# A change to a kernel

A Trainium2 kernel in raw Bass. Each change is traced through the code before it is run; then its result is given, and at the end why.

## The inputs

From the reference program:

~~~python
kernel_name = 'mk_seq_preln_d2_jaxref_r4_cd4da0'
~~~

The reference program's inputs, by name, type and shape:

~~~text
L0_attn_x: float32 [8, 1024, 256]
L0_attn_w_qkv: float32 [768, 256]
L0_attn_w_o: float32 [256, 256]
L0_attn_ln1_g: float32 [256]
L0_attn_ln1_b: float32 [256]
L0_attn_ln2_g: float32 [256]
L0_attn_ln2_b: float32 [256]
L0_attn_mlp_w1: float32 [1024, 256]
L0_attn_mlp_b1: float32 [1024]
L0_attn_mlp_w2: float32 [256, 1024]
L0_attn_mlp_b2: float32 [256]
L0_ffn_W_r: float32 [256, 256]
L0_ffn_W_k: float32 [256, 256]
L0_ffn_W_v: float32 [256, 256]
L0_ffn_mu_r: float32 [256]
L0_ffn_mu_k: float32 [256]
L1_attn_in_proj_w: float32 [1024, 256]
L1_attn_conv_w: float32 [512, 1, 4]
L1_attn_x_proj_w: float32 [96, 512]
L1_attn_dt_proj_w: float32 [512, 64]
L1_attn_dt_proj_b: float32 [512]
L1_attn_A_log: float32 [512, 16]
L1_attn_D: float32 [512]
L1_attn_out_proj_w: float32 [256, 512]
L1_ffn_Wr: float32 [256, 8]
L1_ffn_br: float32 [8]
L1_ffn_W1: float32 [8, 256, 1024]
L1_ffn_b1: float32 [8, 1024]
L1_ffn_W2: float32 [8, 1024, 256]
L1_ffn_b2: float32 [8, 256]
~~~

## The kernel

This version passes the check below. Parts that the changes do not touch are left out, as marked.

~~~python
from contextlib import ExitStack
import concourse.bass as bass
from concourse import mybir
ALU = mybir.AluOpType
ACT = mybir.ActivationFunctionType
AX = mybir.AxisListType
F32 = mybir.dt.float32
BF16 = mybir.dt.bfloat16
U32 = mybir.dt.uint32
P = 128
CREDIT = 4
class Flag:
    def __init__(self, nc, ctx, name, step=1):
        self.sem = ctx.enter_context(nc.semaphore(name))
        self.step = step
        self.count = {"prologue": 0, "body": 0, "epilogue": 0}
    def value(self, place, at):
        part, k = place
        k += CREDIT
        if part != "prologue":
            k += self.count["prologue"]
        if part == "epilogue":
            k += self.count["body"] * at["rounds"]
        if part == "body":
            return (at["round"] * self.count["body"] + k) * self.step
        return k * self.step
def but(n, flag):
    return flag, n
class Queue:
    def __init__(self, program, passed, hold_each=False):
        self.program = program
        self.passed = passed
        self.hold_each = hold_each
        self.items = {"prologue": [], "body": [], "epilogue": []}
    def wait(self, *flags):
        part = self.program.part
        for f in flags:
            f, back = f if isinstance(f, tuple) else (f, 0)
            self.items[part].append(("wait", f, (part, f.count[part] - back)))
    def do(self, fn, signal=None, apart=False):
        part = self.program.part
        if apart and self.items[part] and self.items[part][-1][0] == "wait":
            self.items[part].append(("hold", None, None))
        self.items[part].append(("do", fn, signal))
        if signal is not None:
            signal.count[part] += 1
    def emit(self, eng, part, at):
        waited = {}
        for kind, a, b in self.items[part]:
# ... lines 50 to 57 left out
            else:
                ins = a(eng, at)
                if b is not None:
                    ins.then_inc(b.sem, b.step)
class Program:
    def __init__(self, passed):
        self.part = "prologue"
        self.pe, self.act, self.dve, self.pool = (Queue(self, passed[n]) for n in range(4))
        self.sp = Queue(self, passed[4], hold_each=True)
def interleave(long, short, long_cost, short_cost):
    done_long = done_short = 0.0
    short_left = short is not None
    for cost in long:
        done_long += cost
        while short_left and done_short / short_cost < done_long / long_cost:
            c = next(short, None)
            if c is None:
                short_left = False
            else:
                done_short += c
    if short_left:
        for _ in short:
            pass
def build_block_stack(nc, d):
    BATCH, SEQ, D = d["x"].shape
    KD = D // P
    GT = 4
    G = GT * P
    GROUPS = SEQ // G
    HEADS, HD = 16, 16
    WINDOW = 128
    FF = d["mlp_w1T"].shape[1]
    KF = FF // P
    ED = d["out_wT"].shape[0]
    KE = ED // P
    NS = d["A_log"].shape[1]
    RANK = d["dt_wT"].shape[0]
    TAPS = d["conv_w"].shape[1]
    EXPERTS, _, MFF = d["W1"].shape
    KM = MFF // P
    EPS = 1e-5
    MASKED = -1e30
    QSCALE = float(HD) ** -0.5
    PAIRS = HEADS // 2
    H = G // 2
    CB = 4
    RING, LAG = 4, 2
    ATT = 2.2
    MIDDLE_US, BACK_US, TAIL_US = 42.0, 17.0, 60.0
    SUM_AT = 1
    FRONT_US, SCAN_US = 150.0, 96.0
    assert WINDOW == P and SEQ % G == 0 and HD == 16
    with ExitStack() as ctx:
        def sb(name, shape, dt=F32):
            return ctx.enter_context(nc.sbuf_tensor(name, shape, dt))
        def flag(name, step=1):
            f = Flag(nc, ctx, name, step)
            flags.append(f)
            return f
        flags = []
        banks = [ctx.enter_context(nc.psum_tensor(f"bank{i}", [P, 512], F32)) for i in range(8)]
        filled = [flag(f"filled{i}") for i in range(8)]
        drained = [flag(f"drained{i}") for i in range(8)]
        w_qkv = sb("w_qkv", [P, KD, 3 * D])
        w_o = sb("w_o", [P, KD, D])
        w_1 = sb("w_1", [P, KD, FF])
        w_2 = sb("w_2", [P, KF, D])
        w_r = sb("w_r", [P, KD, D])
        w_k = sb("w_k", [P, KD, D])
        w_v = sb("w_v", [P, KD, D])
        w_in = sb("w_in", [P, KD, 2 * ED])
        w_x = sb("w_x", [P, KE, RANK + 2 * NS])
        w_dt = sb("w_dt", [RANK, ED])
        w_out = sb("w_out", [P, KE, D])
# ... lines 132 to 135 left out
        conv_diag = sb("conv_diag", [P, KE, TAPS, P])
        a_neg = sb("a_neg", [P, KE, NS])
        b2_rows = sb("b2_rows", [P, D])
        ident = sb("ident", [P, P])
        ident_bf = sb("ident_bf", [P, P], BF16)
        band = sb("band", [P, 2, 2, P], BF16)
# ... lines 142 to 152 left out
        assert at_col <= 64
        x_in = sb("x_in", [P, GT, D])
        y = sb("y", [P, GT, D])
        z = sb("z", [P, GT, D])
        ao = z[:, :, :].rearrange("p t c -> p (t c)").rearrange("p (r a k t) -> p r a k t", r=2, a=2, k=KD)
        x1 = sb("x1", [P, GROUPS, GT, D])
        stats = sb("stats", [P, GT, 6])
        mean_var = sb("mean_var", [P, GT, 2])
# ... lines 161 to 179 left out
        xc = sb("xc", [P, KE, G])
        dbc = sb("dbc", [RANK + 2 * NS, G])
        delta = sb("delta", [P, KE, G])
        u = sb("u", [P, KE, G])
        state = sb("state", [P, NS, KE])
        region_s = sb("region_s", [P, 4 * KE * H])
        bx = region_s[:, 0:2 * KE * H].rearrange("p (r e t) -> p r e t", r=2, e=KE)
        hc = region_s[:, 2 * KE * H:4 * KE * H].rearrange("p (r e t) -> p r e t", r=2, e=KE)
        xpT = region_s[:, 0:KE * (TAPS - 1 + G)].rearrange("p (e t) -> p e t", e=KE)
        c_rows = sb("c_rows", [P, 2, CB, H])
        decay = sb("decay", [P, RING, 2, H])
        x3 = sb("x3", [P, GROUPS, GT, D])
        y4T = sb("y4T", [P, KD, SEQ])
        sums = sb("sums", [P, GROUPS, KD])
        mean = sb("mean", [P, KD])
        scores = sb("scores", [1, 8])
# ... lines 196 to 199 left out
        c_dram = nc.dram_tensor("c_rows_dram", (NS, G), F32, kind="Internal").ap()
        s_w = ctx.enter_context(nc.semaphore("weights_landed"))
        s_pool = ctx.enter_context(nc.semaphore("gpsimd_constants"))
        s_diag = ctx.enter_context(nc.semaphore("conv_diag_built"))
        s_act = ctx.enter_context(nc.semaphore("a_neg_built"))
        s_chain = ctx.enter_context(nc.semaphore("constants_step"))
        s_dve = ctx.enter_context(nc.semaphore("vector_constants"))
        x_landed = flag("x_landed", 16)
        c_stored = flag("c_stored", 16)
        c_landed = [flag(f"c_landed{i}", 16) for i in range(2)]
# ... lines 210 to 212 left out
        f = {n: flag(n) for n in (
            "ln_stats", "ln_rstd", "ln_out", "carry_in",
            "neg_max_ready", "q_own_ready", "rden_ready", "rden_wide_ready",
            "aT_ready", "y1_ready", "base_sum", "base_ready", "x1_ready",
            "last_ready", "front_zero", "diff_ready", "mix_ready", "k_sq", "gated", "x2_ready",
            "xp_ready", "tail_ready", "xc_ready", "sp_in", "sp_exp", "sp_ln", "u_ready",
            "bx_ready", "h_used", "decay_ready", "h_ready", "hc_ready", "hc_used", "state_ready", "yd_ready", "yg_ready",
            "mean_sum", "mean_ready", "max_ready", "pick_ready", "out_ready")}
        pg = Program([ctx.enter_context(nc.semaphore(f"held{n}")) for n in range(5)])
        pe, act, dve, pool, sp = pg.pe, pg.act, pg.dve, pg.pool, pg.sp
        x_view = d["x"].rearrange("b (g t p) c -> (b g) p t c", g=GROUPS, p=P)
        out_view = d["out"].rearrange("b (g t p) c -> (b g) p t c", g=GROUPS, p=P)
        def flat(ap):
            return ap.rearrange("p t c -> p (t c)")
        def normalize(src, dst, ready, free=(), readers=(0, 1, 2, 3)):
            dve.wait(ready, f["ln_stats"], f["ln_rstd"])
            for t in range(GT):
                dve.do(lambda e, at, t=t: e.bn_stats(stats[:, t, :], src[:, t, :]),
                       signal=f["ln_stats"] if t == GT - 1 else None)
            dve.wait(f["ln_stats"])
            for t in range(GT):
                dve.do(lambda e, at, t=t: e.bn_aggr(mean_var[:, t, :], stats[:, t, :]), apart=True,
                       signal=f["ln_stats"] if t == GT - 1 else None)
            pool.wait(f["ln_stats"], f["ln_out"])
            pool.do(lambda e, at: e.tensor_scalar(rstd[:, :], mean_var[:, :, 1], EPS, None, ALU.add),
                    apart=True, signal=f["ln_rstd"])
            pool.wait(f["ln_rstd"])
            pool.do(lambda e, at: e.tensor_tensor(rstd[:, :], rstd[:, :], power[:, :], ALU.pow),
                    signal=f["ln_rstd"])
            yield 3
            dve.wait(f["ln_rstd"], *(filled[b] for b in readers), *free)
            for t in range(GT):
                dve.do(lambda e, at, t=t: e.tensor_scalar(
                    dst[:, t, :], src[:, t, :], mean_var[:, t, 0:1], rstd[:, t:t + 1],
                    ALU.subtract, ALU.mult), signal=f["ln_out"] if t == GT - 1 else None)
        def transposed(src, pair, evacuate):
            pe.wait(f["ln_out"])
            for c in range(KD):
                bank = pair[c]
                pe.wait(drained[bank])
                for t in range(GT):
                    pe.do(lambda e, at, t=t, c=c, bank=bank: e.transpose(
                        banks[bank][:, t * P:(t + 1) * P], src[:, t, c * P:(c + 1) * P], ident[:, :]),
                        signal=filled[bank] if t == GT - 1 else None)
            for c in range(KD):
                act.wait(filled[pair[c]])
                act.do(evacuate(c, banks[pair[c]]), signal=drained[pair[c]])
        def product_T(bank, lhsT, rhs, parts, rows=P):
            pe.wait(drained[bank])
            for i in range(parts):
                pe.do(lambda e, at, i=i: e.matmul(banks[bank][0:rows, :], lhsT(i), rhs(i),
                                                  start=(i == 0), stop=(i == parts - 1)),
                      signal=filled[bank] if i == parts - 1 else None)
        def product_rows(bank, n, srcT, weight, parts, bias=None):
            pe.wait(drained[bank])
            for j in range(2):
                t = 2 * n + j
                for i in range(parts):
                    pe.do(lambda e, at, i=i, j=j, t=t: e.matmul(
                        banks[bank][:, j * D:(j + 1) * D], srcT(i, slice(t * P, (t + 1) * P)), weight(i),
                        start=(i == 0), stop=(i == parts - 1 and bias is None)),
                        signal=filled[bank] if (j == 1 and i == parts - 1 and bias is None) else None)
                if bias is not None:
                    pe.do(lambda e, at, j=j: e.matmul(
                        banks[bank][:, j * D:(j + 1) * D], ones_row[:, :], bias, start=False, stop=True),
                        signal=filled[bank] if j == 1 else None)
        def tiles(t, n):
            return flat(t[:, 2 * n:2 * n + 2, :])
        ROWS_B, Y = (4, 5), (6, 7)
        LOW, DT = 2, (3, 0, 1, 6)
        TAIL = (4, 5)
        def front(s, g, prefetch):
            qT = x1[:, g, :, :].rearrange("p t c -> p (t c)").rearrange("p (k t) -> p k t", k=KD)
            yield from normalize(x_in, y, x_landed, [f["base_ready"]])
            yield 3
            yield from normalize(y, z, f["ln_out"], [f["x2_ready"]])
            yield 3
            transposed(z, (0, 1), lambda c, bank: lambda e, at: e.activation(
                nT[:, c, 1:1 + G], bank[:, :], ACT.Identity, bias=col["ln1_b"][:, c:c + 1],
                scale=col["ln1_g"][:, c:c + 1]))
            pool.wait(*filled[0:4], drained[3])
            if g == 0:
                pool.do(lambda e, at: e.memset(kT[:, :, 0:WINDOW], 0.0), apart=True)
                pool.do(lambda e, at: e.memset(v_pad[:, 0, :, :, :, :], 0.0), signal=f["carry_in"])
            else:
                pool.do(lambda e, at: e.tensor_copy(kT[:, :, 0:WINDOW], kT[:, :, G:G + WINDOW]), apart=True)
                pool.do(lambda e, at: e.tensor_copy(v_pad[:, 0, :, :, :, :], v_pad[:, GT, :, :, :, :]),
                        signal=f["carry_in"])
            yield 4
            pe.wait(drained[0], drained[1])
            for m in range(2 * KD):
                bank = (2, 3, 0, 1)[m]
                product_T(bank, lambda i, m=m: w_qkv[:, i, m * P:(m + 1) * P],
                          lambda i: nT[:, i, 1:1 + G], KD)
                if m < KD:
                    act.wait(filled[bank], f["x2_ready"], *(drained[0:4] if m == 0 else ()))
                    act.do(lambda e, at, m=m, bank=bank: e.activation(
                        qT[:, m, :], banks[bank][:, :], ACT.Copy, scale=QSCALE), signal=drained[bank])
                else:
                    dve.wait(filled[bank], f["carry_in"])
                    dve.do(lambda e, at, m=m, bank=bank: e.tensor_copy(
# ... lines 314 to 326 left out
            def own_channels(c, k):
                pool.wait(filled[0], filled[1], drained[2 + k])
                pool.do(lambda e, at: e.tensor_tensor(
                    q_own[:, k, :, :],
                    qT[:, k:k + 1, c * P:(c + 1) * P].broadcast_to([P, 8, P]),
                    col["own"].rearrange("p (h o) -> p h o", o=1).broadcast_to([P, 8, P]), ALU.mult),
                    signal=f["q_own_ready"])
            work = [(c, p) for c in range(GT) for p in range(PAIRS)]
            pe.wait(*drained[0:4])
            def scores_of(n):
# ... lines 337 to 339 left out
                if p % 4 == 0:
                    pe.wait(f["q_own_ready"])
                mask = band_first if (g == 0 and c == 0) else band
                pe.wait(drained[bank])
                pe.do(lambda e, at: e.matmul(banks[bank][:, :], ident_bf[:, :],
# ... lines 345 to 353 left out
                dve.do(lambda e, at: e.tensor_reduce(
                    neg_max[:, 2 * p:2 * p + 2], banks[bank][:, :].rearrange("p (a k) -> p a k", a=2),
                    AX.X, ALU.max, negate=True), signal=f["neg_max_ready"])
                act.wait(f["neg_max_ready"], but(RING - LAG, filled[2]))
                for par in range(2):
                    h = 2 * p + par
# ... lines 360 to 363 left out
            def turn(n):
                bank, r = 2, n % RING
                pe.wait(drained[bank], drained[n % 2])
                for par in range(2):
                    for half in range(2):
                        pe.do(lambda e, at, par=par, half=half: e.transpose(
                            banks[bank][:, (2 * par + half) * P:(2 * par + half + 1) * P],
                            prob[:, r, par, half * P:(half + 1) * P], ident[:, :]),
                            signal=filled[bank] if par and half else None)
                act.wait(filled[bank])
                act.do(lambda e, at: e.activation(
                    flat(probT[:, n % 2, :, :]), banks[bank][:, :], ACT.Copy), signal=drained[bank])
            def values_of(n):
                c, p = work[n]
# ... lines 378 to 388 left out
                if p == PAIRS - 1:
                    pe.wait(f["rden_wide_ready"])
                    for k in range(KD):
                        pe.do(lambda e, at, k=k: e.matmul(
                            banks[bank][:, (KD + k) * P:(KD + k + 1) * P],
                            rden_wide[:, k * P:(k + 1) * P],
                            ident[:, :], start=True, stop=True), signal=filled[bank] if k == KD - 1 else None)
                    act.wait(filled[bank], f["aT_ready"])
                    act.do(lambda e, at: e.activation(ao[:, c % 2, :, :, :], banks[bank][:, :].rearrange(
# ... lines 398 to 402 left out
            own_channels(0, 0)
            for n in range(len(work) + LAG + 1):
                if n > LAG:
                    values_of(n - LAG - 1)
                if n and n % PAIRS == 0:
                    c = n // PAIRS - 1
                    dve.wait(drained[(n - 1) % 2], f["rden_wide_ready"])
# ... lines 410 to 412 left out
                    pool.do(lambda e, at: e.tensor_copy(
                        rden_wide[:, :].rearrange("p (h d) -> p h d", d=HD),
                        rden[:, :].rearrange("p (h o) -> p h o", o=1).broadcast_to([P, HEADS, HD])),
                        apart=True, signal=f["rden_wide_ready"])
                if LAG <= n < len(work) + LAG:
                    turn(n - LAG)
                if n < len(work):
                    scores_of(n)
                if n % 4 == 0 and n + 4 < len(work):
                    c, p = work[n + 4]
                    own_channels(c, p // 4)
                yield ATT
            pe.wait(f["aT_ready"])
            for n in range(GT // 2):
                bank = n
                product_rows(bank, n, lambda i, t: aT[:, i, t], lambda i: w_o[:, i, :], KD)
                dve.wait(filled[bank], f["ln_out"])
                dve.do(lambda e, at, n=n, bank=bank: e.tensor_tensor(
                    tiles(y, n), banks[bank][:, :], tiles(y, n), ALU.add), signal=drained[bank])
            yield 3
            dve.wait(drained[0], drained[1])
# ... lines 434 to 466 left out
            for n in range(GT // 2):
                bank = n
                product_rows(bank, n, lambda i, t: hT[:, i, t], lambda i: w_2[:, i, :], KF)
                dve.wait(filled[bank], f["base_ready"])
                dve.do(lambda e, at, n=n, bank=bank: e.tensor_tensor(
                    tiles(x1[:, g, :, :], n), banks[bank][:, :], tiles(x1[:, g, :, :], n), ALU.add),
# ... lines 473 to 489 left out
            for a, mu in ((1, "mu_k"), (0, "mu_r")):
                for k in range(KD):
                    dve.do(lambda e, at, a=a, mu=mu, k=k: e.scalar_tensor_tensor(
                        out=mixT[:, a, k, :], in0=diff[:, k, :], scalar=col[mu][:, k:k + 1],
                        in1=nT[:, k, 0:G], op0=ALU.mult, op1=ALU.add), signal=f["mix_ready"])
            yield 8
            pe.wait(but(2, f["mix_ready"]))
            for m in range(KD):
                bank = 2 + m
# ... lines 499 to 516 left out
            for n in range(GT // 2):
# ... lines 518 to 520 left out
                dve.do(lambda e, at, n=n, bank=bank: e.scalar_tensor_tensor(
                    out=tiles(z, n), in0=tiles(z, n), scalar=1.0, in1=banks[bank][:, :],
                    op0=ALU.add, op1=ALU.mult), signal=drained[bank])
            for n in range(GT // 2):
                dve.wait(drained[2 + n])
                dve.do(lambda e, at, n=n: e.scalar_tensor_tensor(
                    out=tiles(x1[:, g, :, :], n), in0=tiles(z, n), scalar=0.5,
                    in1=tiles(x1[:, g, :, :], n), op0=ALU.mult, op1=ALU.add), signal=f["x2_ready"])
            yield 3
            yield from normalize(x1[:, g, :, :], z, f["x2_ready"], [f["diff_ready"], f["mix_ready"]])
            yield 3
            transposed(z, (0, 1), lambda c, bank: lambda e, at: e.activation(
                nT[:, c, 1:1 + G], bank[:, :], ACT.Copy))
            yield 3
        def middle(g):
            dve.wait(f["hc_used"], f["tail_ready"], f["hc_ready"])
            if g == 0:
                dve.do(lambda e, at: e.memset(xpT[:, :, 0:TAPS - 1], 0.0), signal=f["xp_ready"])
# ... lines 539 to 571 left out
            pe.wait(drained[0], drained[1], drained[6], drained[7])
            product_T(LOW, lambda i: w_x[:, i, :], lambda i: xc[:, i, :], KE, rows=RANK + 2 * NS)
            act.wait(filled[LOW], c_stored)
            act.do(lambda e, at: e.activation(dbc[:, :], banks[LOW][0:RANK + 2 * NS, :], ACT.Copy),
                   signal=drained[LOW])
            yield 4
            sp.wait(drained[LOW], *c_landed)
            sp.do(lambda e, at: e.dma_start(c_dram, dbc[RANK + NS:RANK + 2 * NS, :]), signal=c_stored)
            sp.wait(c_stored)
            load_c(0)
            pe.wait(drained[LOW])
            for m in range(KE):
# ... lines 584 to 586 left out
                dve.do(lambda e, at, m=m, bank=bank: e.tensor_scalar(
                    delta[:, m, :], banks[bank][:, :], col["dt_b"][:, m:m + 1], 40.0, ALU.add, ALU.min),
                    signal=f["sp_in"])
                yield 1
# ... lines 591 to 597 left out
            for m in range(KE):
                bank = DT[m]
                dve.wait(but(KE - 1 - m, f["sp_ln"]))
                dve.do(lambda e, at, m=m, bank=bank: e.scalar_tensor_tensor(
                    out=delta[:, m, :], in0=banks[bank][:, :], scalar=col["dt_b"][:, m:m + 1],
                    in1=delta[:, m, :], op0=ALU.add, op1=ALU.max), signal=drained[bank])
            for m in range(KE):
                dve.wait(drained[DT[m]])
                dve.do(lambda e, at, m=m: e.tensor_tensor(
                    u[:, m, :], delta[:, m, :], xc[:, m, :], ALU.mult), signal=f["u_ready"])
            yield 4
        def load_c(block):
            half, n0 = divmod(block, NS // CB)
            sp.wait(f["h_used"])
            sp.do(lambda e, at: e.dma_start(
                c_rows[:, block % 2, :, :],
                c_dram[n0 * CB:(n0 + 1) * CB, half * H:(half + 1) * H].rearrange(
                    "(o n) t -> o n t", o=1).broadcast_to([P, CB, H])), signal=c_landed[block % 2])
        def scan(g):
            steps = [(half, n, part) for half in range(2) for n in range(NS) for part in range(2)]
            def place(k):
                half, n, part = steps[k]
                return half, n, part, slice(2 * part, 2 * part + 2), slice(half * H, (half + 1) * H)
            def rows_b(i):
                half, n, _, _, ts = place(2 * i)
                bank = ROWS_B[i % 2]
                sel = ident[0:RANK + 2 * NS, RANK + n:RANK + n + 1].broadcast_to([RANK + 2 * NS, P])
                pe.wait(drained[bank])
                pe.do(lambda e, at: e.matmul(banks[bank][:, 0:H], sel, dbc[:, ts],
                                             start=True, stop=True), signal=filled[bank])
            def states_behind(k):
                return 0 if k < 2 or (g == GROUPS - 1 and k >= NS * 2) else 1
            def times_b(k):
                half, n, part, es, ts = place(k)
                bank = ROWS_B[k // 2 % 2]
                dve.wait(filled[bank], f["u_ready"], but(2 if k > 1 else 0, f["h_used"]),
                         but(states_behind(k), f["state_ready"]), f["tail_ready"])
                dve.do(lambda e, at: e.tensor_tensor(
                    bx[:, k // 2 % 2, es, :], u[:, es, ts],
                    banks[bank][:, 0:H].rearrange("p (o t) -> p o t", o=1).broadcast_to([P, 2, H]),
                    ALU.mult), signal=drained[bank] if part else f["bx_ready"])
            def decays(k):
                half, n, part, es, ts = place(k)
                act.wait(f["u_ready"], but(1 if k > 3 else 0, f["h_ready"]))
                for j in range(2):
                    act.do(lambda e, at, j=j: e.activation(
                        decay[:, k % RING, j, :], delta[:, 2 * part + j, ts], ACT.Exp,
                        scale=a_neg[:, 2 * part + j, n:n + 1]), signal=f["decay_ready"] if j else None)
            def run_h(k):
                half, n, part, es, ts = place(k)
                first = g == 0 and half == 0
                dve.wait(but(min(2, len(steps) - 1 - k), f["decay_ready"]), but(states_behind(k), f["state_ready"]))
                if part == 0 or k == len(steps) - 1:
                    dve.wait(f["bx_ready"], drained[ROWS_B[0]], drained[ROWS_B[1]])
                for j in range(2):
                    m = 2 * part + j
                    dve.do(lambda e, at, j=j, m=m: e.tensor_tensor_scan(
                        bx[:, k // 2 % 2, m, :], decay[:, k % RING, j, :], bx[:, k // 2 % 2, m, :],
                        0.0 if first else state[:, n, m:m + 1], ALU.mult, ALU.add),
                        signal=f["h_ready"] if j else None)
            def times_c(k):
                half, n, part, es, ts = place(k)
                i = k // 2
                pool.wait(f["h_ready"], f["hc_ready"], c_landed[i // CB % 2])
                if n % 2:
                    pool.wait(f["hc_used"])
                pool.do(lambda e, at: e.tensor_tensor(
                    hc[:, n % 2, es, :], bx[:, i % 2, es, :],
                    c_rows[:, (i // CB) % 2, i % CB:i % CB + 1, :].broadcast_to([P, 2, H]), ALU.mult),
                    signal=f["h_used"])
                if n % 2 and part:
                    pool.wait(f["h_used"])
                    for half_e in range(2):
                        es2 = slice(2 * half_e, 2 * half_e + 2)
                        pool.do(lambda e, at, es2=es2: e.tensor_tensor(
                            hc[:, 1, es2, :], hc[:, 0, es2, :], hc[:, 1, es2, :], ALU.add),
                            signal=f["hc_ready"])
            def keep_state(k):
                half, n, part, es, ts = place(k)
                if not (g == GROUPS - 1 and half == 1):
                    act.wait(f["h_ready"])
                    act.do(lambda e, at: e.activation(
                        state[:, n, es], bx[:, k // 2 % 2, es, H - 1], ACT.Copy), signal=f["state_ready"])
            def sum_n(n):
                pe.wait(f["hc_ready"])
                for part in range(2):
                    bank = Y[part]
                    if n == 1:
                        pe.wait(drained[bank])
                    pe.do(lambda e, at, part=part, bank=bank: e.matmul(
                        banks[bank][:, :], ident[:, :], flat(hc[:, 1, 2 * part:2 * part + 2, :]),
                        start=(n == 1), stop=(n == NS - 1)), signal=f["hc_used"])
            def gate(half):
                ts = slice(half * H, (half + 1) * H)
                for m in range(KE):
                    bank, j = Y[m // 2], m % 2
                    dve.wait(f["hc_used"])
                    dve.do(lambda e, at, m=m, bank=bank, j=j: e.scalar_tensor_tensor(
                        out=xc[:, m, ts], in0=xc[:, m, ts], scalar=col["D"][:, m:m + 1],
                        in1=banks[bank][:, j * H:(j + 1) * H], op0=ALU.mult, op1=ALU.add),
                        signal=drained[bank] if j else None)
                dve.wait(drained[Y[0]], drained[Y[1]], f["decay_ready"])
                dve.do(lambda e, at: e.tensor_tensor(
                    delta[:, :, ts], xc[:, :, ts], zs[:, :, ts], ALU.mult), signal=f["yg_ready"])
            pe.wait(drained[LOW])
            for i in range(2):
                rows_b(i)
            for k in range(2):
                decays(k)
            times_b(0)
            for k in range(len(steps) + 1 + SUM_AT):
                if k < len(steps):
                    if k % (2 * CB) == 0 and k // (2 * CB) + 1 < 2 * NS // CB:
                        load_c(k // (2 * CB) + 1)
                    if k + 2 < len(steps):
                        decays(k + 2)
                    if k + 1 < len(steps):
                        times_b(k + 1)
                    run_h(k)
                if 0 < k <= len(steps):
                    keep_state(k - 1)
                if k < len(steps):
                    times_c(k)
                    if k % 2 == 0 and k and k // 2 + 1 < 2 * NS:
                        rows_b(k // 2 + 1)
                if k >= 4 and k % 4 == SUM_AT:
                    sum_n((k - SUM_AT) // 2 % NS - 1 if (k - SUM_AT) // 2 % NS else NS - 1)
                if k > 4 and k % (2 * NS) == SUM_AT:
                    gate((k - SUM_AT) // (2 * NS) - 1)
                yield 1.5
        def back(g):
            pe.wait(f["yg_ready"])
            for n in range(GT // 2):
                bank = TAIL[n]
                product_rows(bank, n, lambda i, t: delta[:, i, t], lambda i: w_out[:, i, :], KE)
                dve.wait(filled[bank], out_stored)
                dve.do(lambda e, at, n=n, bank=bank: e.tensor_tensor(
                    tiles(x3[:, g, :, :], n), banks[bank][:, :], tiles(x1[:, g, :, :], n), ALU.add),
                    signal=drained[bank])
                yield 3.5
            yield from normalize(x3[:, g, :, :], y, drained[TAIL[1]], [f["base_ready"]], TAIL)
            yield 3
            act.wait(f["mean_sum"])
            transposed(y, TAIL, lambda c, bank: lambda e, at: e.activation(
                y4T[:, c, g * G:(g + 1) * G], bank[:, :], ACT.Copy, accum_out=sums[:, g, c:c + 1]))
            yield 3
        def route():
            dve.wait(drained[4], drained[5])
            dve.do(lambda e, at: e.tensor_tensor(mean[:, :], sums[:, 0, :], sums[:, 1, :], ALU.add),
                   signal=f["mean_sum"])
            dve.wait(f["mean_sum"])
            dve.do(lambda e, at: e.tensor_scalar(mean[:, :], mean[:, :], 1.0 / SEQ, None, ALU.mult),
                   signal=f["mean_ready"])
            pe.wait(f["mean_ready"], drained[4])
            for k in range(KD):
                pe.do(lambda e, at, k=k: e.matmul(banks[4][0:1, 0:EXPERTS], mean[:, k:k + 1],
                                                  w_route[:, k, :], start=(k == 0), stop=False))
            pe.do(lambda e, at: e.matmul(banks[4][0:1, 0:EXPERTS], ones_row[:, 0:1], b_route[:, :],
                                         start=False, stop=True), signal=filled[4])
            dve.wait(filled[4], f["pick_ready"])
            dve.do(lambda e, at: e.tensor_copy(scores[:, :], banks[4][0:1, 0:EXPERTS]), signal=drained[4])
            dve.wait(drained[4])
            dve.do(lambda e, at: e.max(top[:, :], scores[:, :]), apart=True, signal=f["max_ready"])
            dve.wait(f["max_ready"])
            dve.do(lambda e, at: e.max_index(top_i[:, :], top[:, :], scores[:, :]), apart=True,
                   signal=f["pick_ready"])
            sp.wait(f["pick_ready"])
            def load_expert(e, at):
                at["pick"] = e.value_load(top_i[0:1, 0:1], min_val=0, max_val=EXPERTS - 1)
                return e.dma_start(w_1[:, :, :], d["W1"][bass.ds(at["pick"], 1)].rearrange(
                    "e (k p) f -> p (e k) f", p=P))
            sp.do(load_expert, signal=w_picked)
            sp.do(lambda e, at: e.dma_start(w_2[:, :, :], d["W2"][bass.ds(at["pick"], 1)].rearrange(
                "e (k p) f -> p (e k) f", p=P)), signal=w_picked)
            sp.do(lambda e, at: e.dma_start(e_b1[:, :], d["b1"][bass.ds(at["pick"], 1)].rearrange(
                "e p k -> (e p) k")), signal=w_picked)
            sp.do(lambda e, at: e.dma_start(e_b2[:, :], d["b2"][bass.ds(at["pick"], 1)]),
                  signal=w_picked)
            yield 10
        def expert(more):
            pe.wait(w_picked, *drained[4:6])
            for g in range(GROUPS):
                for m in range(KM):
                    bank = TAIL[m % 2]
                    product_T(bank, lambda i, m=m: w_1[:, i, m * P:(m + 1) * P],
                              lambda i, g=g: y4T[:, i, g * G:(g + 1) * G], KD)
                    act.wait(filled[bank], w_picked)
                    act.do(lambda e, at, m=m, bank=bank: e.activation(
                        hT[:, m, :], banks[bank][:, :], ACT.Relu, bias=e_b1[:, m:m + 1]),
                        signal=drained[bank])
                    yield 1.7
                pe.wait(*drained[4:6])
                for n in range(GT // 2):
                    bank = TAIL[n]
                    product_rows(bank, n, lambda i, t: hT[:, i, t], lambda i: w_2[:, i, :], KM,
                                 bias=e_b2[:, :])
                    dve.wait(filled[bank], f["ln_out"])
                    dve.do(lambda e, at, g=g, n=n, bank=bank: e.tensor_tensor(
                        tiles(x3[:, g, :, :], n), banks[bank][:, :], tiles(x3[:, g, :, :], n), ALU.add),
                        signal=drained[bank])
                    yield 7
                sp.wait(*drained[4:6])
                sp.do(lambda e, at, g=g: e.dma_start(
                    out_view[bass.ds(at["round"] * GROUPS + g, 1)].rearrange("o p t c -> (o p) t c"),
                    x3[:, g, :, :]), signal=out_stored)
            if more:
                for dst, src in MLP_WEIGHTS:
                    sp.do(lambda e, at, dst=dst, src=src: e.dma_start(dst, src), signal=w_back)
        MLP_WEIGHTS = (
            (w_1[:, :, :], d["mlp_w1T"].rearrange("(k p) n -> p k n", p=P)),
            (w_2[:, :, :], d["mlp_w2T"].rearrange("(k p) n -> p k n", p=P)),
        )
        def alone(stream):
            for _ in stream:
                pass
        def tail(more):
            yield from back(1)
            yield from route()
            yield from expert(more)
        pg.part = "prologue"
        sp.do(lambda e, at: e.dma_start(x_in[:, :, :], x_view[0]), signal=x_landed)
        alone(front(0, 0, 1))
        alone(middle(0))
        for part, last in (("body", False), ("epilogue", True)):
            pg.part = part
            interleave(front(0, 1, None if last else GROUPS), scan(0), FRONT_US, SCAN_US)
            interleave(middle(1), back(0), MIDDLE_US, BACK_US)
            if last:
                alone(scan(1))
                alone(tail(False))
            else:
                interleave(front(1, 0, GROUPS + 1), scan(1), FRONT_US, SCAN_US)
                interleave(middle(0), tail(True), MIDDLE_US, TAIL_US)
        block = ctx.enter_context(nc.Block())
        WEIGHTS = (
            (w_qkv[:, :, :], d["w_qkvT"].rearrange("(k p) n -> p k n", p=P)),
            (w_o[:, :, :], d["w_oT"].rearrange("(k p) n -> p k n", p=P)),
            (w_r[:, :, :], d["W_rT"].rearrange("(k p) n -> p k n", p=P)),
            (w_k[:, :, :], d["W_kT"].rearrange("(k p) n -> p k n", p=P)),
            (w_v[:, :, :], d["W_vT"].rearrange("(k p) n -> p k n", p=P)),
            (w_in[:, :, :], d["in_wT"].rearrange("(k p) n -> p k n", p=P)),
            (w_x[:, :, :], d["x_wT"].rearrange("(k p) n -> p k n", p=P)),
            (w_dt[:, :], d["dt_wT"]),
            (w_out[:, :, :], d["out_wT"].rearrange("(k p) n -> p k n", p=P)),
            (w_route[:, :, :], d["Wr"].rearrange("(k p) n -> p k n", p=P)),
            (b_route[:, :], d["br"]),
            (conv_w[:, :, :], d["conv_w"].rearrange("(k p) n -> p k n", p=P)),
            (a_neg[:, :, :], d["A_log"].rearrange("(k p) n -> p k n", p=P)),
            (b2_rows[:, :], d["mlp_b2"].broadcast_to([P, D])),
        ) + MLP_WEIGHTS + tuple((col[n], d[n]) for n in ("ln1_g", "ln1_b", "ln2_g", "ln2_b", "mlp_b1", "mu_r", "mu_k",
                                          "dt_b", "D"))
        def run(e, queue):
            queue.emit(e, "prologue", {"round": 0})
            with e.Fori(0, BATCH - 1) as i:
                queue.emit(e, "body", {"round": i})
            queue.emit(e, "epilogue", {"round": BATCH - 1, "rounds": BATCH - 1})
        def constants(e):
            e.wait_ge(s_w, 16 * len(WEIGHTS))
            e.wait_ge(s_pool, 1)
            e.wait_ge(s_dve, 3)
            e.wait_ge(s_diag, 1)
            e.wait_ge(s_act, 2)
        @block.sync
        def _(e):
            for fl in flags:
                e.sem_inc(fl.sem, CREDIT * fl.step)
            for dst, src in WEIGHTS:
                e.dma_start(dst, src).then_inc(s_w, 16)
            constants(e)
            run(e, sp)
            e.wait_ge(out_stored.sem, out_stored.step * (CREDIT + BATCH * GROUPS))
        @block.gpsimd
        def _(e):
            e.memset(ident[:, :], 0.0).then_inc(s_chain, 1)
            e.memset(band[:, :, :, :], 0.0).then_inc(s_chain, 1)
            e.memset(v_pad[:, :, :, :, :, :], 0.0)
# ... lines 874 to 877 left out
            e.wait_ge(s_chain, 3)
            e.affine_select(out=ident[:, :], in_=ident[:, :], compare_op=ALU.not_equal, fill=1.0, base=0,
                            pattern=[[-1, P]], channel_multiplier=1).then_inc(s_chain, 1)
            e.affine_select(out=band[:, :, 0, :], in_=band[:, :, 0, :], compare_op=ALU.is_gt, fill=MASKED,
# ... lines 882 to 884 left out
            e.wait_ge(s_chain, 6)
            e.tensor_copy(ident_bf[:, :], ident[:, :])
            e.tensor_copy(band_first[:, :, :, :], band[:, :, :, :]).then_inc(s_chain, 1)
            e.wait_ge(s_chain, 7)
# ... lines 889 to 892 left out
        def _(e):
# ... lines 894 to 903 left out
            ins.then_inc(s_dve, 1)
            e.wait_ge(s_w, 16 * len(WEIGHTS))
            e.wait_ge(s_pool, 1)
            for m in range(KE):
                for k in range(TAPS):
                    ins = e.tensor_scalar(conv_diag[:, m, k, :], ident[:, :], conv_w[:, m, k:k + 1], None,
                                          ALU.mult)
            ins.then_inc(s_diag, 1)
# ... lines 912 to 914 left out
        def _(e):
            e.wait_ge(s_w, 16 * len(WEIGHTS))
            e.activation(a_neg[:, :, :], a_neg[:, :, :], ACT.Exp).then_inc(s_act, 1)
            e.wait_ge(s_act, 1)
            e.activation(a_neg[:, :, :], a_neg[:, :, :], ACT.Copy, scale=-1.0).then_inc(s_act, 1)
            constants(e)
            run(e, act)
        @block.tensor
        def _(e):
            constants(e)
            run(e, pe)
def kernel(**inputs):
    import numpy as np
    import concourse.bacc as bacc
    from concourse.bass_utils import run_bass_kernel_spmd
    a = {n: np.asarray(v) for n, v in inputs.items()}
    def columns(v):
        return np.ascontiguousarray(v.reshape(-1, P).T)
    def transposed(v):
        return np.ascontiguousarray(v.T)
    arrays = {
        "x": a["L0_attn_x"],
# ... lines 937 to 955 left out
    d = {n: nc.dram_tensor(f"in_{n}", v.shape, mybir.dt.from_np(v.dtype), kind="ExternalInput").ap()
         for n, v in arrays.items()}
    x = arrays["x"]
    d["out"] = nc.dram_tensor("out_y", x.shape, mybir.dt.from_np(x.dtype), kind="ExternalOutput").ap()
    build_block_stack(nc, d)
    r = run_bass_kernel_spmd(nc, [{f"in_{n}": v for n, v in arrays.items()}], core_ids=[0])
    return r.results[0]["out_y"]
~~~

## The check

Each version is built for the chip and then run in the instruction-level simulator with its race detector on. The run must end, and the outputs must be finite and agree with the reference within bounds. A version can fail by a data race, a semaphore race, a deadlock, NaN or inf, wrong values, a read of memory that it has not written, or a refusal by the build. The simulator fills memory that was never written with NaN and refuses most reads of bytes that still belong to an earlier tile.

## Change 1, to the kernel above

~~~diff
--- before.py
+++ after.py
@@ -104,7 +104,7 @@
     RING, LAG = 4, 2
     ATT = 2.2
     MIDDLE_US, BACK_US, TAIL_US = 42.0, 17.0, 60.0
-    SUM_AT = 1
+    SUM_AT = 2
     FRONT_US, SCAN_US = 150.0, 96.0
     assert WINDOW == P and SEQ % G == 0 and HD == 16
     with ExitStack() as ctx:
@@ -281,12 +281,13 @@
         ROWS_B, Y = (4, 5), (6, 7)
         LOW, DT = 2, (3, 0, 1, 6)
         TAIL = (4, 5)
+        def head():
+            yield from normalize(x_in, y, x_landed, [f["base_ready"]])
+            yield 3
+            yield from normalize(y, z, f["ln_out"], [f["x2_ready"]], range(6))
+            yield 3
         def front(s, g, prefetch):
             qT = x1[:, g, :, :].rearrange("p t c -> p (t c)").rearrange("p (k t) -> p k t", k=KD)
-            yield from normalize(x_in, y, x_landed, [f["base_ready"]])
-            yield 3
-            yield from normalize(y, z, f["ln_out"], [f["x2_ready"]])
-            yield 3
             transposed(z, (0, 1), lambda c, bank: lambda e, at: e.activation(
                 nT[:, c, 1:1 + G], bank[:, :], ACT.Identity, bias=col["ln1_b"][:, c:c + 1],
                 scale=col["ln1_g"][:, c:c + 1]))
@@ -626,12 +627,14 @@
                 pe.do(lambda e, at: e.matmul(banks[bank][:, 0:H], sel, dbc[:, ts],
                                              start=True, stop=True), signal=filled[bank])
             def states_behind(k):
-                return 0 if k < 2 or (g == GROUPS - 1 and k >= NS * 2) else 1
+                return 0 if k < 3 or (g == GROUPS - 1 and k >= NS * 2) else 2
             def times_b(k):
                 half, n, part, es, ts = place(k)
                 bank = ROWS_B[k // 2 % 2]
                 dve.wait(filled[bank], f["u_ready"], but(2 if k > 1 else 0, f["h_used"]),
                          but(states_behind(k), f["state_ready"]), f["tail_ready"])
+                if n % 2:
+                    dve.wait(f["hc_ready"])
                 dve.do(lambda e, at: e.tensor_tensor(
                     bx[:, k // 2 % 2, es, :], u[:, es, ts],
                     banks[bank][:, 0:H].rearrange("p (o t) -> p o t", o=1).broadcast_to([P, 2, H]),
@@ -659,18 +662,17 @@
                 half, n, part, es, ts = place(k)
                 i = k // 2
                 pool.wait(f["h_ready"], f["hc_ready"], c_landed[i // CB % 2])
-                if n % 2:
-                    pool.wait(f["hc_used"])
+                pool.wait(f["state_ready"] if n % 2 else but(2, f["hc_used"]) if k > 3 else f["hc_used"])
                 pool.do(lambda e, at: e.tensor_tensor(
-                    hc[:, n % 2, es, :], bx[:, i % 2, es, :],
+                    bx[:, 1, es, :] if n % 2 else hc[:, n // 2 % 2, es, :], bx[:, i % 2, es, :],
                     c_rows[:, (i // CB) % 2, i % CB:i % CB + 1, :].broadcast_to([P, 2, H]), ALU.mult),
                     signal=f["h_used"])
                 if n % 2 and part:
                     pool.wait(f["h_used"])
-                    for half_e in range(2):
-                        es2 = slice(2 * half_e, 2 * half_e + 2)
+                    for p2 in range(2):
+                        es2 = slice(2 * p2, 2 * p2 + 2)
                         pool.do(lambda e, at, es2=es2: e.tensor_tensor(
-                            hc[:, 1, es2, :], hc[:, 0, es2, :], hc[:, 1, es2, :], ALU.add),
+                            hc[:, n // 2 % 2, es2, :], hc[:, n // 2 % 2, es2, :], bx[:, 1, es2, :], ALU.add),
                             signal=f["hc_ready"])
             def keep_state(k):
                 half, n, part, es, ts = place(k)
@@ -685,7 +687,7 @@
                     if n == 1:
                         pe.wait(drained[bank])
                     pe.do(lambda e, at, part=part, bank=bank: e.matmul(
-                        banks[bank][:, :], ident[:, :], flat(hc[:, 1, 2 * part:2 * part + 2, :]),
+                        banks[bank][:, :], ident[:, :], flat(hc[:, n // 2 % 2, 2 * part:2 * part + 2, :]),
                         start=(n == 1), stop=(n == NS - 1)), signal=f["hc_used"])
             def gate(half):
                 ts = slice(half * H, (half + 1) * H)
@@ -711,13 +713,13 @@
                         load_c(k // (2 * CB) + 1)
                     if k + 2 < len(steps):
                         decays(k + 2)
+                if 0 < k <= len(steps):
+                    keep_state(k - 1)
+                    times_c(k - 1)
+                if k < len(steps):
                     if k + 1 < len(steps):
                         times_b(k + 1)
                     run_h(k)
-                if 0 < k <= len(steps):
-                    keep_state(k - 1)
-                if k < len(steps):
-                    times_c(k)
                     if k % 2 == 0 and k and k // 2 + 1 < 2 * NS:
                         rows_b(k // 2 + 1)
                 if k >= 4 and k % 4 == SUM_AT:
@@ -735,10 +737,10 @@
                     tiles(x3[:, g, :, :], n), banks[bank][:, :], tiles(x1[:, g, :, :], n), ALU.add),
                     signal=drained[bank])
                 yield 3.5
-            yield from normalize(x3[:, g, :, :], y, drained[TAIL[1]], [f["base_ready"]], TAIL)
+            yield from normalize(x3[:, g, :, :], z, drained[TAIL[1]], (), range(6))
             yield 3
             act.wait(f["mean_sum"])
-            transposed(y, TAIL, lambda c, bank: lambda e, at: e.activation(
+            transposed(z, TAIL, lambda c, bank: lambda e, at: e.activation(
                 y4T[:, c, g * G:(g + 1) * G], bank[:, :], ACT.Copy, accum_out=sums[:, g, c:c + 1]))
             yield 3
         def route():
@@ -813,15 +815,23 @@
         def tail(more):
             yield from back(1)
             yield from route()
+            if more:
+                yield from head()
             yield from expert(more)
         pg.part = "prologue"
         sp.do(lambda e, at: e.dma_start(x_in[:, :, :], x_view[0]), signal=x_landed)
+        alone(head())
         alone(front(0, 0, 1))
         alone(middle(0))
+        alone(head())
         for part, last in (("body", False), ("epilogue", True)):
             pg.part = part
             interleave(front(0, 1, None if last else GROUPS), scan(0), FRONT_US, SCAN_US)
-            interleave(middle(1), back(0), MIDDLE_US, BACK_US)
+            def back_head():
+                yield from back(0)
+                if not last:
+                    yield from head()
+            interleave(middle(1), back_head(), MIDDLE_US, BACK_US)
             if last:
                 alone(scan(1))
                 alone(tail(False))
~~~

### Trace

1. Hunks in order.
- SUM_AT 1 to 2: moves `sum_n` and `gate` one trip later; loop length 66 to 67 (with NS taken as 16, 64 steps).
- New `head()`: two normalizes (x_in to y, y to z), second with readers range(6); removed from `front`.
- `states_behind`: back count 2 from k = 3.
- `times_b`: extra DVE wait on hc_ready for odd n.
- `times_c`: new pool waits; odd n writes bx[:,1] in place; even n writes hc slot n//2%2; the add goes to that slot.
- `sum_n` reads hc slot n//2%2.
- Scan loop: keep_state(k-1) and times_c(k-1) now precede times_b(k+1), run_h(k).
- `back`: normalizes into z instead of y, free list empty, readers range(6); transposes z.
- `tail`, prologue, `back_head`: placements of `head()`.

2. Wait semantics. `wait` records `f.count[part] - back` at trace time, so every wait names signals already traced. Part of `emit` is left out.

3. times_b(k+1) overwrites bx[:, slot, es], last used by step k-3. At trip k, times_c up to k-1 is traced: h_used count k. `but(2 ...)` asks for k-2 signals, steps 0..k-3. Closed. For k+1 = 2, 3 the wait reaches back two, before this scan or to step 0 minus; those slots are first uses, and `tail_ready` still guards xpT.

4. state_ready in times_b(k+1): keep_state up to k-1 gives count k; back 2 covers steps 0..k-3, the needed reader. In run_h(k), state[:, n] was written 32 steps earlier. For g = 1, k >= 32, back 0; step 31 is traced by trip 32. Closed.

5. The add reads bx[:,1]. The add for n = 1 is traced at trip 4 (times_c(3)). Next writer of bx[:,1] is times_b(6), n = 3, at trip 5, with `dve.wait(f["hc_ready"])`, which covers both adds. Closed.

6. In-place product on bx[:,1,es] against keep_state's read of column H-1: keep_state(k-1) is traced directly before times_c(k-1), and `pool.wait(f["state_ready"])` for odd n covers it. `h_ready` at trip k covers run_h(k-1).

7. hc slots. times_c(8), n = 4, slot 0, is traced at trip 9. sum_n(1) is at trip 6 (k%4 == 2; (6-2)//2 - 1 = 1), sum_n(3) at trip 10. At trip 9 the hc_used count is 2, from sum_n(1) only. `but(2, f["hc_used"])` asks for count 0 of this scan. So the write to hc[:,0] for n = 4 does not wait directly on sum_n(1), the PE reader of hc[:,0]. Same at times_c(9), trip 10: traced before sum_n(3) in that trip, so count 2, back 2, again 0.

8. Is there an indirect order? times_c(8) waits h_ready through run_h(8), trip 8. run_h(8), part 0, waits bx_ready and drained[4], drained[5]; times_b(8) (trip 7) and times_b(9) (trip 8) wait filled[4], bank for i = 4. rows_b(i) is traced at trip k with k//2+1 = i: rows_b(4) at trip 6, before sum_n(1) in the same trip (`rows_b` sits in the `k < len(steps)` block, `sum_n` after). So filled[4] covers only PE work before sum_n(1). rows_b(5), bank 5, is at trip 8, after times_b(9) and run_h(8); times_b(10) at trip 9 waits filled[5], but it is traced after times_c(8). Pool's other waits in times_c(8): hc_ready (own), c_landed[i//CB%2], i = 4, slot 1: load_c(1) at trip 0. None passes through sum_n(1).

9. Could the interleaved `front` supply the edge? Between trips, front work adds pool waits such as `pool.wait(filled[0], filled[1], drained[2 + k])` in own_channels, and DVE waits on filled banks; a PE signal traced after trip 6 that DVE waits on before run_h(8) would chain. Scan trips cost 1.5 of 96 against front pieces of 2.2 of 150, about one trip per attention step, and scores_of (partly left out) has a DVE reduce on a freshly filled bank each step. The Trainium skill, page "TensorE: Matmul & The Clock Gate", states that matmuls complete in program order, so that chain is plausible in the interleaved scans. It is absent in the epilogue: `alone(scan(1))` has no front. There only the scan's own cross-engine edges remain, and none of them passes through `sum_n(1)`. The PE read of hc[:,0] by sum_n(1) and the pool write for n = 4 are unordered: a write-after-read race, repeated every four trips. In time, sum_n(1) probably runs early, so values may be right, but no semaphore orders them.

10. head placement, z. `transposed(z, (0,1))` at the start of front waits `f["ln_out"]`. In the prologue: head, front(0,0), middle(0), head. front's last transposed read z before; head's normalize waits filled[0..5]. Body: front(0,1) uses z from that head. Then back(0) writes z, transposes it, head rewrites z with readers range(6) covering filled[4], filled[5]. front(1,0) follows. In tail: back(1), route, head, expert; the next body front(0,1) uses z. back's write to z waits filled[0..5], covering front's final transposes; DVE readers of z in front are followed by front's own DVE wait on `x2_ready`.

11. x_in. The prefetch DMA lies in left-out lines of front. head waits x_landed at latest count, so each head follows a traced prefetch: prologue front prefetches group 1, body front(0,1) prefetches GROUPS, front(1,0) GROUPS+1. Epilogue uses the tail's head; no head after. Consistent, as far as printed. The prefetch's waits against head's reads are not visible.

12. y. head writes y with free base_ready, after front's last use; front adds into y with wait `f["ln_out"]`. back no longer touches y. In expert, `dve.wait(filled[bank], f["ln_out"])` still covers back's normalize read of x3. stats and rstd shared between normalizes keep their waits. Closed on printed lines.

13. gate at k%32 == 2: k = 34, half 0, after sum_n(15) at k = 34 ((32//2)%16 = 0 gives NS-1); k = 66 in range(67) for half 1. times_c(63) at trip 64 precedes. gate(0) writes delta[:, :, first half] after decay_ready; xc reads wait hc_used. sum_n(1) of half 1 at trip 38 waits drained[Y]. Closed. Operands remain SBUF for pool; no build issue, no space growth.

14. Forecast. The one fault found is step 7 to 9: `but(2, f["hc_used"])` reaches one sum too far back, so the pool write to hc slot n//2%2 is unordered against the preceding `sum_n` read of that slot. Interleaved scans may be covered by front's chains, but the epilogue's lone scan(1) has no such chain. No deadlock is seen since all waits name earlier traced signals. A data race is expected.

Verdict before the run: it fails with a data race (chance of passing: 12 in 100).

### Result

The version failed with a data race.

~~~text
RaceCondition: Single-core race (core 0)
WRITE(region_s) without proper synchronization with prior op READ(region_s) which is PE instruction #954, but this WRITE is only synchronized with PE instructions through #953.
Prior Instruction I-10989 :  PE Matmult wait:S[drained6]>=R[PE_tmp_10986] out=[dt.float32@bank6_set:[[512, 128], [1, 512]]] in=[dt.float32@region_s_set+2048:[[4096, 128], [1, 512]], dt.float32@ident_set:[[128, 128], [1, 128]]] start_tensor_calc=True stop_tensor_calc=False tile_size=(128, 128) tile_position=(0, 0)  update:S[hc_used]++1
Current Instruction I-1100 :  PL TensorTensor wait:S[hc_used]>=R[Pool_tmp_997] out=[dt.float32@region_s_set+2048:[[4096, 128], [1, 512]]] in=[dt.float32@region_s_set:[[4096, 128], [1, 512]], dt.float32@c_rows_set+1024:[[2048, 128], [0, 2], [1, 256]]] op=AluOpType.mult  update:S[h_used]++1
~~~

## Trying a fix

Step 7 found it: PE #954 is `sum_n(1)` part 0, reading `region_s`+2048 (`hc` slot 0); the Pool write, `c_rows`+1024, is `times_c(40)`, the counterpart in half 1 of step 7's `times_c(8)`, whose `but(2, f["hc_used"])` goes. The same late placement makes `load_c(2)` precede `times_c(7)`, reader of its slot; that is mended too.

~~~diff
--- before.py
+++ after.py
@@ -663,5 +663,5 @@
                 i = k // 2
                 pool.wait(f["h_ready"], f["hc_ready"], c_landed[i // CB % 2])
-                pool.wait(f["state_ready"] if n % 2 else but(2, f["hc_used"]) if k > 3 else f["hc_used"])
+                pool.wait(f["state_ready"] if n % 2 else f["hc_used"])
                 pool.do(lambda e, at: e.tensor_tensor(
                     bx[:, 1, es, :] if n % 2 else hc[:, n // 2 % 2, es, :], bx[:, i % 2, es, :],
@@ -710,6 +710,4 @@
             for k in range(len(steps) + 1 + SUM_AT):
                 if k < len(steps):
-                    if k % (2 * CB) == 0 and k // (2 * CB) + 1 < 2 * NS // CB:
-                        load_c(k // (2 * CB) + 1)
                     if k + 2 < len(steps):
                         decays(k + 2)
@@ -718,4 +716,6 @@
                     times_c(k - 1)
                 if k < len(steps):
+                    if k % (2 * CB) == 0 and k // (2 * CB) + 1 < 2 * NS // CB:
+                        load_c(k // (2 * CB) + 1)
                     if k + 1 < len(steps):
                         times_b(k + 1)
~~~

At trips 9 and 10 the latest `hc_used` count is that of `sum_n(1)`, the last reader of slot 0, and the pattern repeats every four trips. At trip 8 `load_c(2)` now waits for `times_c(7)`, whose own `c_landed[0]` wait no longer counts that load. Both waits name earlier traced signals, so no deadlock is expected. The remaining risk is the moved `head()` against left-out readers and the prefetch. Chance of passing: 80 in 100.

The patched version passed the check.

The pass bears out the full `hc_used` wait, which cures the reported race and keeps the change. No run tested the `load_c` hunk alone, and no message showed that fault, so it rests on the code order only. The load now waits for `times_c(7)`, the last reader of its slot, as it did in the original kernel. The offsets fit `times_c(40)` in half 1 as well as `times_c(8)`. The patched version was not run on a chip.

## Why change 1 failed

The rule comes from the code: `wait` fixes its value as the count traced so far minus the back count, so the count must reach the last reader of the slot where no other chain of waits orders that reader. The original kernel had a full `hc_used` wait before each write of slot 1, the slot that `sum_n` read.

A chip is exposed too: the Trainium skill, "Trainium Architecture — The Big Picture", states that engines synchronize only through semaphores, so a late matmul would sum overwritten data (not run).

The trace in hindsight. Step 7 decided it, and step 8 holds: no other wait leads to the reader.

Steps 9 and 14 rested on left-out lines of `scores_of` and guessed that `front` might cover the interleaved scans, leaving the epilogue as the sure site. The waits in the message take register values, as `at["round"]` gives in the body, so the race likely arose in an interleaved scan, uncovered.

Step 1 listed the move of `times_c(k - 1)`, but no later step recounted `load_c` against it. In change 1 the `c_landed[0]` wait of `times_c(7)` counts `load_c(2)`, which waits only for the steps through `times_c(6)`. So by the code `times_c(7)` reads a row of block 2 in place of block 0, which gives wrong values and not a race. Step 14, which names only the `hc_used` fault, missed this one.

Step 11 rested on the unseen prefetch, and step 10 closed z on the `filled[0..5]` waits and on front's `x2_ready` wait; the patched version keeps those lines, and its pass settles them for the check only.

To carry over. When a change alternates a buffer between slots, or moves a reader or a writer of it in the loop, recount every wait that guards an overwrite at the point where it is traced, with or without a back count. The signals counted there, minus any back count, must still include the last reader of the slot being overwritten, unless another chain of waits orders that reader before the write.
